# A change to a kernel

A Trainium2 kernel in Tile for eight cores. Each change is traced through the code before it is run; then its result is given, and at the end why.

## The inputs

From the reference program:

~~~python
kernel_name = 'mk_hybrid_d1_jaxref_r8_fc5d6f'
~~~

The reference program's inputs, by name, type and shape, before any split over the cores:

~~~text
L0_attn_a_x: bfloat16 [1, 2048, 128]
L0_attn_a_adaptive_scale: bfloat16 [16]
L0_attn_a_Wq: bfloat16 [1024, 128]
L0_attn_a_bq: bfloat16 [1024]
L0_attn_a_Wk: bfloat16 [1024, 128]
L0_attn_a_bk: bfloat16 [1024]
L0_attn_a_Wv: bfloat16 [1024, 128]
L0_attn_a_bv: bfloat16 [1024]
L0_attn_a_Wo: bfloat16 [128, 1024]
L0_attn_a_bo: bfloat16 [128]
L0_attn_a_gamma: bfloat16 [128]
L0_attn_a_beta: bfloat16 [128]
L0_attn_b_w_aq: bfloat16 [128, 8, 128]
L0_attn_b_w_ak: bfloat16 [128, 8, 128]
L0_attn_b_w_av: bfloat16 [128, 8, 128]
L0_attn_b_w_ao: bfloat16 [8, 128, 128]
L0_ffn_W1: bfloat16 [128, 512]
L0_ffn_b1: bfloat16 [512]
L0_ffn_W2: bfloat16 [512, 128]
L0_ffn_b2: bfloat16 [128]
~~~

## The kernel

This version passes the check below. Lines that stand in the diff are not repeated here, as marked.

~~~python
import math
import ml_dtypes
import numpy as np
import concourse.bass as bass
from concourse import masks, mybir
F32 = mybir.dt.float32
BF = mybir.dt.bfloat16
I32 = mybir.dt.int32
ACT = mybir.ActivationFunctionType
OP = mybir.AluOpType
AX = mybir.AxisListType
# ... lines 12 to 18 stand in the diff
RL_HI = math.exp(70.0)
NEG = -1e30
def input_shard_spec():
    eight = ("core_a", "core_b", "hbm")
    return {
        "L0_attn_a_Wq": (eight, None),
        "L0_attn_a_Wk": (eight, None),
        "L0_attn_a_Wv": (eight, None),
        "L0_attn_a_bq": (eight,),
        "L0_attn_a_adaptive_scale": (eight,),
        "L0_attn_b_w_aq": (None, eight, None),
        "L0_attn_b_w_ak": (None, eight, None),
        "L0_attn_b_w_av": (None, eight, None),
    }
def _rope_tables():
    half = 64
    f = np.power(10000.0, -np.arange(half, dtype=np.float64) / half)
    rad = np.arange(N, dtype=np.float64)[None, :] * f[:, None]
    c, s = np.cos(rad), np.sin(rad)
    return (
        np.concatenate([c, c], 0).astype(ml_dtypes.bfloat16),
# ... lines 40 to 45 stand in the diff
    x2 = g("L0_attn_a_x").rearrange("b n d -> (b n) d")
    out2 = out.rearrange("b n d -> (b n) d")
    cos_np, sin_np = _rope_tables()
    cos_d = nc.inline_tensor(cos_np, name="rope_cos")
    sin_d = nc.inline_tensor(sin_np, name="rope_sin")
    with (
        tc.sbuf_pool(name="cst", bufs=1) as cst,
        tc.sbuf_pool(name="big", bufs=1) as big,
        tc.sbuf_pool(name="wk", bufs=2) as wk,
        tc.sbuf_pool(name="pp", bufs=6) as pp,
        tc.psum_pool(name="ps", bufs=3) as ps,
    ):
        def s_ps():
            return ps.tile([128, 1024], F32, name="s_ps", tag="s", bufs=3)
        def m_ps(shape, dt):
            return ps.tile(shape, dt, name="m_ps", tag="m", bufs=1)
        def av_ps(shape):
            return ps.tile(shape, F32, name="av_ps", tag="av", bufs=1)
        nc.scalar.preload_act_table(ACT.Exp)
# ... lines 65 to 72 stand in the diff
        wv = cst.tile([128, 128], BF, name="wv")
        nc.scalar.dma_start(out=wkk[:], in_=g("L0_attn_a_Wk"))
        nc.scalar.dma_start(out=wq[:], in_=g("L0_attn_a_Wq"))
        nc.scalar.dma_start(out=wv[:], in_=g("L0_attn_a_Wv"))
        bq = cst.tile([128, 1], BF, name="bq")
        nc.scalar.dma_start(out=bq[:], in_=g("L0_attn_a_bq").unsqueeze(1))
        sc2 = cst.tile([128, 2], BF, name="sc2")
# ... lines 80 to 371 stand in the diff
        def gather(dst, src):
# ... lines 373 to 466 stand in the diff
~~~

## The check

Each version is built for the chip and then run in the instruction-level simulator with its race detector on. The run must end, and the outputs must be finite and agree with the reference within bounds. A version can fail by a data race, a semaphore race, a deadlock, NaN or inf, wrong values, a read of memory that it has not written, or a refusal by the build. The simulator fills memory that was never written with NaN and refuses most reads of bytes that still belong to an earlier tile. Tile gives a tile its slot at its first write; tiles of one tag take their slots in the order in which the code first writes them, while other ready work may be reordered; a deadlock over slots is found when the kernel is built. The race detector takes semaphore waits and drains, with what follows from them, as order. Queue order serves between TensorE's matmuls and transposes, except in the row-tile case below; on another engine it does not order a compute instruction's write after an earlier compute instruction's read, whatever the distance. It also counts as data races, when nothing orders them, two engines on one PSUM bank and 32-partition quadrant, reads included; two matmuls from different row tiles of one tiling mode into one bank and quadrant; and two Pool instructions in which different Q7 cores both read or both write the same 16 partitions, the cores being counted from each operand's start partition. A wait on an engine's compute instruction covers its earlier compute instructions. Most reads of SBUF or PSUM bytes last written under another tensor's name are refused, padding included.

## Change 1, to the kernel above

~~~diff
--- before.py
+++ after.py
@@ -12,7 +12,8 @@
 EPS = 1e-5
 N = 2048
 GROUPS = [list(range(8))]
-CHUNKS = [(0, 1024), (1024, 512), (1536, 512)]
+CHUNKS = [(0, 1024, 128, 1), (1024, 512, 64, 1), (1536, 256, 32, 1), (1792, 256, 128, 2)]
+LAST = len(CHUNKS) - 1
 SUB = 256
 SHIFT = 70.0
 RL_LO = math.exp(-80.0)
@@ -40,6 +41,10 @@
         np.concatenate([s, s], 0).astype(ml_dtypes.bfloat16),
     )
 def kernel(tc, ins, outs):
+    ET = mybir.EngineType
+    with tc.manual_schedule(engines={ET.PE, ET.Activation, ET.DVE, ET.Pool}):
+        _emit(tc, ins, outs)
+def _emit(tc, ins, outs):
     nc = tc.nc
     out = outs[0][:, :, :]
     g = lambda k: ins[k][tuple(slice(None) for _ in ins[k].shape)]
@@ -65,8 +70,8 @@
         xt = big.tile([128, 16, 128], BF, name="xt")
         for b in range(4):
             nc.sync.dma_start(
-                out=xt[:, 4 * b : 4 * b + 4, :],
-                in_=x2[512 * b : 512 * b + 512, :].rearrange("(p t) d -> p t d", t=4),
+                out=xt[:, 4 * b : 4 * b + 4, :].rearrange("p (k t) d -> p k t d", k=2),
+                in_=x2[512 * b : 512 * b + 512, :].rearrange("(k p t) d -> p k t d", k=2, t=2),
             )
         wq = cst.tile([128, 128], BF, name="wq")
         wkk = cst.tile([128, 128], BF, name="wkk")
@@ -80,292 +85,205 @@
         nc.scalar.dma_start(out=sc2[:], in_=g("L0_attn_a_adaptive_scale").unsqueeze(0).to_broadcast([128, 2]))
         ident = cst.tile([128, 128], BF, name="ident")
         masks.make_identity(nc, ident[:])
-        maskn = cst.tile([128, 128], BF, name="maskn")
-        nc.gpsimd.memset(maskn[:], 0.0)
-        nc.gpsimd.affine_select(out=maskn[:], in_=maskn[:], compare_op=OP.is_ge, fill=NEG, base=0, pattern=[[1, 128]], channel_multiplier=-1)
-        maskq = cst.tile([128, 128], BF, name="maskq")
-        nc.gpsimd.memset(maskq[:], 0.0)
-        nc.gpsimd.affine_select(out=maskq[:], in_=maskq[:], compare_op=OP.is_ge, fill=NEG, base=0, pattern=[[-1, 128]], channel_multiplier=1)
         half = cst.tile([128, 4], F32, name="half")
         nc.gpsimd.memset(half[:], -0.5)
-        phalf = cst.tile([128, 2], F32, name="phalf")
-        nc.gpsimd.memset(phalf[:], 0.5)
-        ones_f = cst.tile([128, 128], F32, name="ones_f")
-        nc.gpsimd.memset(ones_f[:], 1.0)
         ones_r = cst.tile([1, 128], BF, name="ones_r")
         nc.gpsimd.memset(ones_r[:], 1.0)
-        wo = cst.tile([128, 1024], BF, name="wo")
-        nc.sync.dma_start(out=wo[:], in_=g("L0_attn_a_Wo"))
-        bo = cst.tile([1, 128], BF, name="bo")
-        nc.sync.dma_start(out=bo[:], in_=g("L0_attn_a_bo").unsqueeze(0))
+        VA = big.tile([128, 16, 2, 65], BF, name="VA")
+        nc.gpsimd.memset(VA[:, :, :, 64:65], 1.0)
+        def load(name, shape, src, eng=nc.sync):
+            t = cst.tile(shape, BF, name=name)
+            eng.dma_start(out=t[:], in_=src)
+            return t
+        wo = load("wo", [128, 1024], g("L0_attn_a_Wo"))
+        bo = load("bo", [1, 128], g("L0_attn_a_bo").unsqueeze(0))
         bv = cst.tile([128, 8], BF, name="bv")
         with nc.allow_non_contiguous_dma(reason="1024 biases onto partitions, once"):
             nc.sync.dma_start(out=bv[:], in_=g("L0_attn_a_bv").rearrange("(s p) -> p s", p=128))
-        gam = cst.tile([128, 128], BF, name="gam")
-        nc.sync.dma_start(out=gam[:], in_=g("L0_attn_a_gamma").unsqueeze(0).to_broadcast([128, 128]))
-        bet = cst.tile([128, 128], BF, name="bet")
-        nc.sync.dma_start(out=bet[:], in_=g("L0_attn_a_beta").unsqueeze(0).to_broadcast([128, 128]))
-        w1 = cst.tile([128, 512], BF, name="w1")
-        nc.sync.dma_start(out=w1[:], in_=g("L0_ffn_W1"))
-        b1 = cst.tile([1, 512], BF, name="b1")
-        nc.sync.dma_start(out=b1[:], in_=g("L0_ffn_b1").unsqueeze(0))
-        w2 = cst.tile([128, 4, 128], BF, name="w2")
-        nc.sync.dma_start(out=w2[:], in_=g("L0_ffn_W2").rearrange("(i p) m -> p i m", p=128))
-        b2 = cst.tile([1, 128], BF, name="b2")
-        nc.sync.dma_start(out=b2[:], in_=g("L0_ffn_b2").unsqueeze(0))
-        waq = cst.tile([128, 128], BF, name="waq")
-        wak = cst.tile([128, 128], BF, name="wak")
-        wav = cst.tile([128, 128], BF, name="wav")
-        nc.sync.dma_start(out=waq[:], in_=g("L0_attn_b_w_aq").rearrange("m h d -> m (h d)"))
-        nc.sync.dma_start(out=wak[:], in_=g("L0_attn_b_w_ak").rearrange("m h d -> m (h d)"))
-        nc.sync.dma_start(out=wav[:], in_=g("L0_attn_b_w_av").rearrange("m h d -> m (h d)"))
-        wao = cst.tile([128, 8, 128], BF, name="wao")
-        nc.sync.dma_start(out=wao[:], in_=g("L0_attn_b_w_ao").rearrange("h d m -> d h m"))
-        cosT = big.tile([128, N], BF, name="cosT")
-        sinT = big.tile([128, N], BF, name="sinT")
-        nc.sync.dma_start(out=cosT[:], in_=cos_d[:, :])
-        nc.sync.dma_start(out=sinT[:], in_=sin_d[:, :])
         pid = nc.sync.partition_id()
         xo = []
-        for c, (t0, n) in enumerate(CHUNKS):
-            r = n // 8
-            t = cst.tile([128, 128], BF, name=f"xo{c}")
-            nc.sync.dma_start(out=t[:r, :], in_=x2[bass.ds(pid * r + t0, r), :])
+        for c, (t0, n, r, nt) in enumerate(CHUNKS):
+            t = cst.tile([128, nt, 128], BF, name=f"xo{c}")
+            if nt == 1:
+                nc.sync.dma_start(out=t[:r, 0, :], in_=x2[bass.ds(pid * r + t0, r), :])
+            else:
+                nc.sync.dma_start(out=t[:], in_=x2[t0 : t0 + n, :].rearrange("(j p) d -> p j d", p=128))
             xo.append(t)
-        def transpose_to(dst, src):
-            tp = m_ps([128, 128], BF)
-            nc.tensor.transpose(tp[:], src, ident[:])
-            nc.vector.tensor_copy(dst, tp[:])
+        gam = load("gam", [128, 128], g("L0_attn_a_gamma").unsqueeze(0).to_broadcast([128, 128]))
+        bet = load("bet", [128, 128], g("L0_attn_a_beta").unsqueeze(0).to_broadcast([128, 128]))
+        w1 = load("w1", [128, 512], g("L0_ffn_W1"))
+        b1 = load("b1", [1, 512], g("L0_ffn_b1").unsqueeze(0))
+        w2 = load("w2", [128, 4, 128], g("L0_ffn_W2").rearrange("(i p) m -> p i m", p=128))
+        b2 = load("b2", [1, 128], g("L0_ffn_b2").unsqueeze(0))
+        waq = load("waq", [128, 128], g("L0_attn_b_w_aq").rearrange("m h d -> m (h d)"))
+        wak = load("wak", [128, 128], g("L0_attn_b_w_ak").rearrange("m h d -> m (h d)"))
+        wav = load("wav", [128, 128], g("L0_attn_b_w_av").rearrange("m h d -> m (h d)"))
+        wao = load("wao", [128, 8, 128], g("L0_attn_b_w_ao").rearrange("h d m -> d h m"))
+        cosT = load("cosT", [128, N], cos_d[:, :])
+        sinT = load("sinT", [128, N], sin_d[:, :])
+        xn = big.tile([128, 16, 128], BF, name="xn")
+        xnT = big.tile([128, N], BF, name="xnT")
+        QT = big.tile([128, N], BF, name="QT")
+        KT = big.tile([128, N], BF, name="KT")
+        QB = big.tile([128, N], BF, name="QB")
+        KB = big.tile([128, N], BF, name="KB")
+        VB = big.tile([128, 16, 129], BF, name="VB")
+        zR = big.tile([128, N], BF, name="zR")
+        rlA = big.tile([128, 8, 4], F32, name="rlA")
+        rlB = big.tile([128, 8, 2], F32, name="rlB")
+        veA = big.tile([128, LAST + 2], F32, name="veA")
+        aT = [big.tile([128, c[1]], BF, name=f"aT{i}") for i, c in enumerate(CHUNKS)]
+        aR = [big.tile([128, 8, c[2] * c[3]], BF, name=f"aR{i}") for i, c in enumerate(CHUNKS)]
+        zT = [big.tile([128, c[2]], BF, name=f"zT{i}") for i, c in enumerate(CHUNKS)]
+        oT = [big.tile([128, c[1]], BF, name=f"oT{i}") for i, c in enumerate(CHUNKS)]
+        oR = [big.tile([128, 8, c[2] * c[3]], BF, name=f"oR{i}") for i, c in enumerate(CHUNKS)]
+        fS = [big.tile([128, c[3], 128], BF, name=f"fS{i}") for i, c in enumerate(CHUNKS)]
+        fR = [big.tile([128, 8, 128], BF, name=f"fR{i}") for i in range(LAST)]
+        xnO = [cst.tile([128, c[3], 128], F32, name=f"xnO{i}") for i, c in enumerate(CHUNKS)]
+        xbO = [cst.tile([128, c[3], 128], F32, name=f"xbO{i}") for i, c in enumerate(CHUNKS)]
+        x2O = [cst.tile([128, c[3], 128], F32, name=f"x2O{i}") for i, c in enumerate(CHUNKS)]
         wqT = cst.tile([128, 128], BF, name="wqT")
         wkT = cst.tile([128, 128], BF, name="wkT")
         wvT = cst.tile([128, 128], BF, name="wvT")
-        transpose_to(wkT[:], wkk[:])
-        transpose_to(wqT[:], wq[:])
-        transpose_to(wvT[:], wv[:])
+        wp = s_ps()
+        wpb = wp[:].bitcast(BF)
+        for i, w in enumerate((wkk, wq, wv)):
+            nc.tensor.transpose(wpb[:, 128 * i : 128 * i + 128], w[:], ident[:])
+        for i, d in enumerate((wkT, wqT, wvT)):
+            nc.scalar.copy(d[:], wpb[:, 128 * i : 128 * i + 128])
         asc8 = cst.tile([128, 1], F32, name="asc8")
-        nc.vector.tensor_scalar(asc8[0:64, :], sc2[0:64, 0:1], 0.125, None, op0=OP.mult)
-        nc.vector.tensor_scalar(asc8[64:128, :], sc2[64:128, 1:2], 0.125, None, op0=OP.mult)
         bqs = cst.tile([128, 1], F32, name="bqs")
-        nc.vector.tensor_tensor(bqs[:], bq[:], asc8[:], op=OP.mult)
         woT = cst.tile([128, 8, 128], BF, name="woT")
         brow = cst.tile([1, 128], BF, name="brow")
+        waqs = cst.tile([128, 128], BF, name="waqs")
+        waks = cst.tile([128, 128], BF, name="waks")
         def late_weights():
-            for i in range(8):
-                transpose_to(woT[:, i, :], wo[:, 128 * i : 128 * i + 128])
+            for k in range(2):
+                tp = m_ps([128, 4, 128], BF)
+                for i in range(4):
+                    j = 4 * k + i
+                    nc.tensor.transpose(tp[:, i, :], wo[:, 128 * j : 128 * j + 128], ident[:])
+                nc.vector.tensor_copy(woT[:, 4 * k : 4 * k + 4, :], tp[:])
+                yield
             bp = m_ps([1, 128], F32)
             for i in range(8):
                 nc.tensor.matmul(bp[:], bv[:, i : i + 1], woT[:, i, :], start=(i == 0), stop=(i == 7))
             nc.vector.tensor_tensor(brow[:], bp[:], bo[:], op=OP.add)
-        waqs = cst.tile([128, 128], BF, name="waqs")
-        waks = cst.tile([128, 128], BF, name="waks")
-        def rope_weights():
             for d, s in ((waqs, waq), (waks, wak)):
                 nc.gpsimd.tensor_scalar(d[:, 0:64], s[:, 64:128], -1.0, None, op0=OP.mult)
                 nc.gpsimd.tensor_copy(d[:, 64:128], s[:, 0:64])
-        xn = big.tile([128, 16, 128], BF, name="xn")
-        xnT = big.tile([128, N], BF, name="xnT")
-        QT = big.tile([128, N], BF, name="QT")
-        KT = big.tile([128, N], BF, name="KT")
-        VA = big.tile([128, 16, 2, 65], BF, name="VA")
-        nc.gpsimd.memset(VA[:, :, :, 64:65], 1.0)
-        def prep_block(b):
-            st = wk.tile([128, 4, 6], F32, name="st4")
+            nc.gpsimd.memset(VB[:, :, 128:129], 1.0)
+            nc.gpsimd.memset(veA[:], 0.0)
+            yield
+        ln_of = {}
+        def stats_block(b):
+            st = wk.tile([128, 4, 6], F32, name="st4", bufs=4)
             for t in range(4):
                 nc.vector.bn_stats(st[:, t, :], xt[:, 4 * b + t, :])
-            sm = wk.tile([128, 4], F32, name="sm4")
+            sm = wk.tile([128, 4], F32, name="sm4", bufs=4)
             df = wk.tile([128, 4], F32, name="df4")
             m2 = wk.tile([128, 4], F32, name="m24")
+            nc.vector.tensor_tensor(df[:], st[:, :, 1], st[:, :, 4], op=OP.subtract)
             nc.vector.tensor_tensor(m2[:], st[:, :, 2], st[:, :, 5], op=OP.add)
-            nc.vector.tensor_tensor(df[:], st[:, :, 1], st[:, :, 4], op=OP.subtract)
             nc.vector.tensor_tensor(sm[:], st[:, :, 1], st[:, :, 4], op=OP.add)
             nc.vector.tensor_tensor(df[:], df[:], df[:], op=OP.mult)
-            nc.vector.scalar_tensor_tensor(m2[:], df[:], 32.0, m2[:], op0=OP.mult, op1=OP.add)
             nc.vector.tensor_scalar(m2[:], m2[:], 1.0 / 128, EPS, op0=OP.mult, op1=OP.add)
             nc.vector.tensor_scalar(sm[:], sm[:], 0.5, None, op0=OP.mult)
-            rs = wk.tile([128, 4], F32, name="rs4")
+            nc.vector.scalar_tensor_tensor(m2[:], df[:], 0.25, m2[:], op0=OP.mult, op1=OP.add)
+            rs = wk.tile([128, 4], F32, name="rs4", bufs=4)
             nc.gpsimd.tensor_tensor(rs[:], m2[:], half[:], op=OP.pow)
+            ln_of[b] = (sm, rs)
+        def norm_block(b):
+            sm, rs = ln_of[b]
             for t in range(4):
-                nc.vector.tensor_scalar(xn[:, 4 * b + t, :], xt[:, 4 * b + t, :], sm[:, t : t + 1], rs[:, t : t + 1], op0=OP.subtract, op1=OP.mult)
+                eng = nc.vector if t < 3 else nc.gpsimd
+                eng.tensor_scalar(xn[:, 4 * b + t, :], xt[:, 4 * b + t, :], sm[:, t : t + 1], rs[:, t : t + 1], op0=OP.subtract, op1=OP.mult)
             blk = slice(512 * b, 512 * b + 512)
             tp = m_ps([128, 4, 128], BF)
             for t in range(4):
                 nc.tensor.transpose(tp[:, t, :], xn[:, 4 * b + t, :], ident[:])
             nc.scalar.copy(xnT[:, blk], tp[:].rearrange("p t f -> p (t f)"))
+        def q_evac(b, src):
+            nc.vector.tensor_scalar(QT[:, 512 * b : 512 * b + 512], src, asc8[:], bqs[:], op0=OP.mult, op1=OP.add)
+        def proj_block(b):
+            blk = slice(512 * b, 512 * b + 512)
             kq = s_ps()
             nc.tensor.matmul(kq[:, 0:512], wkT[:], xnT[:, blk], start=True, stop=True)
-            nc.tensor.matmul(kq[:, 512:1024], wqT[:], xnT[:, blk], start=True, stop=True)
+            if b == 0:
+                nc.tensor.matmul(kq[:, 512:1024], wqT[:], xnT[:, blk], start=True, stop=True)
             nc.scalar.copy(KT[:, blk], kq[:, 0:512])
-            nc.vector.tensor_scalar(QT[:, blk], kq[:, 512:1024], asc8[:], bqs[:], op0=OP.mult, op1=OP.add)
+            if b == 0:
+                q_evac(0, kq[:, 512:1024])
+        def v_block(b):
             vp = m_ps([128, 4, 2, 64], F32)
             for t in range(4):
                 nc.tensor.matmul(vp[:, t, :, :].rearrange("p h d -> p (h d)"), xnT[:, 512 * b + 128 * t : 512 * b + 128 * t + 128], wvT[:], start=True, stop=True)
             nc.vector.tensor_copy(VA[:, 4 * b : 4 * b + 4, :, 0:64], vp[:])
-        rlA = big.tile([128, 8, 4], F32, name="rlA")
-        rlB = big.tile([128, 8, 2], F32, name="rlB")
-        aT = [big.tile([128, n], BF, name=f"aT{c}") for c, (t0, n) in enumerate(CHUNKS)]
-        aR = [big.tile([128, 8, n // 8], BF, name=f"aR{c}") for c, (t0, n) in enumerate(CHUNKS)]
-        zT = [big.tile([128, n // 8], BF, name=f"zT{c}") for c, (t0, n) in enumerate(CHUNKS)]
-        zR = big.tile([128, N], BF, name="zR")
-        oT = [big.tile([128, n], BF, name=f"oT{c}") for c, (t0, n) in enumerate(CHUNKS)]
-        oR = [big.tile([128, 8, n // 8], BF, name=f"oR{c}") for c, (t0, n) in enumerate(CHUNKS)]
-        fS = [big.tile([128, 130], BF, name=f"fS{c}") for c in range(len(CHUNKS))]
-        fR = [big.tile([128, 8, 130], BF, name=f"fR{c}") for c in range(len(CHUNKS))]
-        def chunk_of(tok):
-            for c, (t0, n) in enumerate(CHUNKS):
-                if t0 <= tok < t0 + n:
-                    return c
-        def attn_a_group(s, grp, av, mT):
-            q0 = s * SUB
-            S = [s_ps(), s_ps()]
-            with tc.manual_schedule(engines={mybir.EngineType.PE}):
-                for kl in range(4):
-                    kt = 4 * grp + kl
-                    for h in range(2):
-                        hs = slice(64 * h, 64 * h + 64)
-                        o = S[h][:, kl * SUB : kl * SUB + SUB]
-                        nc.tensor.matmul(o, KT[hs, 128 * kt : 128 * kt + 128], QT[hs, q0 : q0 + SUB], start=True, stop=mT is None)
-                        if mT is not None:
-                            for j in range(2):
-                                r = h * 16 + 2 * s + j
-                                nc.tensor.matmul(o[:, 128 * j : 128 * j + 128], ident[0:32, r : r + 1].to_broadcast([32, 128]), mT[:], start=False, stop=True, skip_group_check=True)
-            for h in range(2):
-                P = pp.tile([128, 4, SUB], BF, name="pA", tag="p")
-                bias = -SHIFT if mT is None else 0.0
-                nc.scalar.activation(P[:].rearrange("p a b -> p (a b)"), S[h][:], ACT.Exp, bias=bias)
-                for kl in range(4):
-                    kt = 4 * grp + kl
-                    for j in range(2):
-                        nc.tensor.matmul(
-                            av[:, 2 * j + h, :], P[:, kl, 128 * j : 128 * j + 128], VA[:, kt, h, :],
-                            start=(kt == 0 and h == 0 and j == 0), stop=(kt == 15), skip_group_check=True,
-                        )
-        def attn_a_sub(s, mT=None, before=None):
-            av = av_ps([128, 4, 65])
-            for grp in range(4):
-                if before:
-                    before(grp)
-                attn_a_group(s, grp, av, mT)
-            nc.vector.reciprocal(rlA[:, s, :], av[:, :, 64])
-            at = wk.tile([128, 4, 64], BF, name="at")
-            nc.vector.tensor_tensor(at[:], av[:, :, 0:64], rlA[:, s, :].unsqueeze(2).to_broadcast([128, 4, 64]), op=OP.mult)
-            tp = m_ps([128, 2, 128], BF)
-            for j in range(2):
-                nc.tensor.transpose(tp[:, j, :], at[:, 2 * j : 2 * j + 2, :].rearrange("p a d -> p (a d)"), ident[:])
-            c = chunk_of(s * SUB)
-            l0 = (s // 2) * 512 - CHUNKS[c][0]
-            dst = aT[c][:, l0 : l0 + 512].rearrange("p (a t) -> p t a", t=4)
-            t0 = 2 * (s % 2)
-            nc.vector.tensor_copy(dst[:, t0 : t0 + 2, :], tp[:])
-        def pieces(s):
-            lst = [(kt, 0, 256) for kt in range(2 * s)]
-            lst += [(2 * s, 0, 256), (2 * s + 1, 128, 128)]
-            return lst
-        def attn_b_sub(s, mT=None):
-            q0 = s * SUB
-            av = av_ps([128, 2, 129])
-            lst = pieces(s)
-            first = True
-            while lst:
-                cur, lst = lst[:4], lst[4:]
-                S = s_ps()
-                w = 0
-                for kt, qo, n in cur:
-                    o = S[:, w : w + n]
-                    diag = kt >= 2 * s
-                    nc.tensor.matmul(o, KB[:, 128 * kt : 128 * kt + 128], QB[:, q0 + qo : q0 + qo + n], start=True, stop=not diag and mT is None, skip_group_check=True)
-                    if diag:
-                        nc.tensor.matmul(o[:, 0:128], ident[:], maskn[:], start=False, stop=mT is None, skip_group_check=True)
-                    if mT is not None:
-                        for j in range(n // 128):
-                            r = 2 * s + qo // 128 + j
-                            nc.tensor.matmul(o[:, 128 * j : 128 * j + 128], ident[0:16, r : r + 1].to_broadcast([16, 128]), mT[:], start=False, stop=True, skip_group_check=True)
-                    w += n
-                P = pp.tile([128, 1024], BF, name="pB", tag="p")
-                nc.scalar.activation(P[:, 0:w], S[:, 0:w], ACT.Exp, scale=1.0 / 128)
-                w = 0
-                for kt, qo, n in cur:
-                    for j in range(n // 128):
-                        qt = qo // 128 + j
-                        nc.tensor.matmul(av[:, qt, :], P[:, w : w + 128], VB[:, kt, :], start=first, stop=(kt == 2 * s + qt), skip_group_check=True)
-                        first = False
-                        w += 128
-            nc.vector.reciprocal(rlB[:, s, :], av[:, :, 128])
-            ot = wk.tile([128, 2, 128], BF, name="ot")
-            nc.vector.tensor_tensor(ot[:], av[:, :, 0:128], rlB[:, s, :].unsqueeze(2).to_broadcast([128, 2, 128]), op=OP.mult)
-            tp = m_ps([128, 2, 128], BF)
-            for j in range(2):
-                nc.tensor.transpose(tp[:, j, :], ot[:, j, :], ident[:])
-            c = chunk_of(q0)
-            l0 = q0 - CHUNKS[c][0]
-            nc.vector.tensor_copy(oT[c][:, l0 : l0 + 256], tp[:].rearrange("p a b -> p (a b)"))
-        def ln_rows(dst, src, r):
-            st = wk.tile([128, 6], F32, name="st")
-            mv = wk.tile([128, 2], F32, name="mv")
-            ve = wk.tile([128, 1], F32, name="ve")
-            rs = wk.tile([128, 1], F32, name="rs")
-            nc.vector.bn_stats(st[:r, :], src)
-            nc.vector.bn_aggr(mv[:r, :], st[:r, :])
-            nc.vector.tensor_scalar(ve[:r, :], mv[:r, 1:2], EPS, None, op0=OP.add)
-            nc.gpsimd.tensor_tensor(rs[:r, :], ve[:r, :], half[:r, 0:1], op=OP.pow)
-            nc.vector.tensor_scalar(dst, src, mv[:r, 0:1], rs[:r, :], op0=OP.subtract, op1=OP.mult)
-        def to_T(dst, src, r):
-            tp = m_ps([128, 128], BF)
-            nc.tensor.transpose(tp[:, :r], src, ident[:r, :r])
-            nc.vector.tensor_copy(dst, tp[:, :r])
-        def ffn(dst, src, r):
-            nx = wk.tile([128, 128], BF, name="nx")
-            ln_rows(nx[:r, :], src, r)
-            nxT = wk.tile([128, 128], BF, name="nxT")
-            to_T(nxT[:, :r], nx[:r, :], r)
-            hp = m_ps([128, 4, 128], F32)
+        def late_q(b):
+            qp = m_ps([128, 512], F32)
+            nc.tensor.matmul(qp[:], wqT[:], xnT[:, 512 * b : 512 * b + 512], start=True, stop=True)
+            q_evac(b, qp[:])
+            yield
+        def rstd(src, r, nt, keep=None):
+            st = wk.tile([128, nt, 6], F32, name=f"st{nt}")
+            mv = wk.tile([128, nt, 2], F32, name=f"mv{nt}", bufs=4)
+            for j in range(nt):
+                nc.vector.bn_stats(st[:r, j, :], src[:r, j, :])
+            for j in range(nt):
+                nc.vector.bn_aggr(mv[:r, j, :], st[:r, j, :])
+            ve = wk.tile([128, nt], F32, name=f"ve{nt}") if keep is None else keep
+            nc.vector.tensor_scalar(ve[:r, :], mv[:r, :, 1], EPS, None, op0=OP.add)
+            rs = wk.tile([128, nt], F32, name=f"rs{nt}", bufs=4)
+            nc.gpsimd.tensor_tensor(rs[:r, :], ve[:r, :], half[:r, 0:nt], op=OP.pow)
+            return mv, rs
+        def normalize(dst, src, ln, r, nt):
+            mv, rs = ln
+            for j in range(nt):
+                nc.vector.tensor_scalar(dst[:r, j, :], src[:r, j, :], mv[:r, j, 0:1], rs[:r, j : j + 1], op0=OP.subtract, op1=OP.mult)
+        def to_T(dst, src, r, nt):
+            tp = m_ps([128, nt * r], BF)
+            for j in range(nt):
+                nc.tensor.transpose(tp[:, r * j : r * j + r], src[:r, j, :], ident[:r, :r])
+            nc.vector.tensor_copy(dst, tp[:])
+        def rows(name, nt, dt=F32):
+            return wk.tile([128, nt, 128], dt, name=f"{name}{nt}")
+        def ffn(dst, src, ln, r, nt):
+            w = r * nt
+            nx = rows("nx", nt, BF)
+            normalize(nx, src, ln, r, nt)
+            nxT = wk.tile([128, 256], BF, name="nxT")
+            to_T(nxT[:, :w], nx, r, nt)
+            yield
+            hp = s_ps() if nt > 1 else m_ps([128, 512], F32)
             for i in range(4):
-                nc.tensor.matmul(hp[:, i, :r], b1[:, 128 * i : 128 * i + 128], ones_r[:, :r], start=True, stop=False, skip_group_check=True)
-                nc.tensor.matmul(hp[:, i, :r], w1[:, 128 * i : 128 * i + 128], nxT[:, :r], start=False, stop=True, skip_group_check=True)
-            hT = wk.tile([128, 4, 128], BF, name="hT")
-            nc.vector.tensor_scalar(hT[:, :, :r], hp[:, :, :r], 0.0, None, op0=OP.max)
-            fp = m_ps([128, 128], F32)
-            nc.tensor.matmul(fp[:r, :], ones_r[:, :r], b2[:], start=True, stop=False)
-            for i in range(4):
-                nc.tensor.matmul(fp[:r, :], hT[:, i, :r], w2[:, i, :], start=False, stop=(i == 3))
-            nc.vector.tensor_tensor(dst, fp[:r, :], src, op=OP.add)
-        xnO = [cst.tile([128, 128], F32, name=f"xnO{c}") for c in range(len(CHUNKS))]
-        xbO = [cst.tile([128, 128], F32, name=f"xbO{c}") for c in range(len(CHUNKS))]
-        x2O = [cst.tile([128, 128], F32, name=f"x2O{c}") for c in range(len(CHUNKS))]
+                o = hp[:, w * i : w * i + w]
+                for j in range(nt):
+                    nc.tensor.matmul(o[:, r * j : r * j + r], b1[:, 128 * i : 128 * i + 128], ones_r[:, :r], start=True, stop=False, skip_group_check=True)
+                    nc.tensor.matmul(o[:, r * j : r * j + r], w1[:, 128 * i : 128 * i + 128], nxT[:, r * j : r * j + r], start=False, stop=True, skip_group_check=True)
+            hT = wk.tile([128, 4, 256], BF, name="hT")
+            nc.vector.tensor_scalar(hT[:, :, :w], hp[:, 0 : 4 * w].rearrange("p (i w) -> p i w", i=4), 0.0, None, op0=OP.max)
+            yield
+            fp = m_ps([128, nt, 128], F32)
+            for j in range(nt):
+                nc.tensor.matmul(fp[:r, j, :], ones_r[:, :r], b2[:], start=True, stop=False, skip_group_check=True)
+                for i in range(4):
+                    nc.tensor.matmul(fp[:r, j, :], hT[:, i, r * j : r * j + r], w2[:, i, :], start=False, stop=(i == 3), skip_group_check=True)
+            nc.vector.tensor_tensor(dst[:r, :, :], fp[:r, :, :], src[:r, :, :], op=OP.add)
         def own_rows(c):
-            r = CHUNKS[c][1] // 8
-            ln_rows(xnO[c][:r, :], xo[c][:r, :], r)
-            nc.gpsimd.tensor_tensor(xbO[c][:r, :], xo[c][:r, :], bet[:r, :], op=OP.add)
-        def post_a(c):
-            r = CHUNKS[c][1] // 8
-            yp = m_ps([128, 128], F32)
-            nc.tensor.matmul(yp[:r, :], ones_r[:, :r], brow[:], start=True, stop=False)
-            for i in range(8):
-                nc.tensor.matmul(yp[:r, :], aR[c][:, i, :], woT[:, i, :], start=False, stop=(i == 7))
-            y = wk.tile([128, 128], F32, name="y")
-            nc.vector.tensor_tensor(y[:r, :], yp[:r, :], xnO[c][:r, :], op=OP.add)
-            t = wk.tile([128, 128], F32, name="t")
-            ln_rows(t[:r, :], y[:r, :], r)
-            nc.vector.tensor_tensor(t[:r, :], t[:r, :], gam[:r, :], op=OP.mult)
-            x1 = wk.tile([128, 128], F32, name="x1")
-            nc.vector.tensor_tensor(x1[:r, :], t[:r, :], xbO[c][:r, :], op=OP.add)
-            ffn(x2O[c][:r, :], x1[:r, :], r)
-            z = wk.tile([128, 128], BF, name="z")
-            ln_rows(z[:r, :], x2O[c][:r, :], r)
-            to_T(zT[c][:], z[:r, :], r)
-        def post_b(c, last):
-            r = CHUNKS[c][1] // 8
-            rp = m_ps([128, 128], F32)
-            for i in range(8):
-                nc.tensor.matmul(rp[:r, :], oR[c][:, i, :], wao[:, i, :], start=(i == 0), stop=(i == 7))
-            x3 = wk.tile([128, 128], F32, name="x3")
-            nc.vector.tensor_tensor(x3[:r, :], rp[:r, :], x2O[c][:r, :], op=OP.add)
-            ffn(fS[c][:r, 0:128], x3[:r, :], r)
-            if last is not None:
-                nc.vector.tensor_copy(fS[c][:r, 128:129], last[:r, :])
-            else:
-                nc.vector.memset(fS[c][:r, 128:129], 0.0)
-            nc.vector.memset(fS[c][:r, 129:130], 0.0)
-        def a2a(dst, src, r):
+            t0, n, r, nt = CHUNKS[c]
+            ln = rstd(xo[c], r, nt)
+            normalize(xnO[c], xo[c], ln, r, nt)
+            nc.gpsimd.tensor_tensor(xbO[c][:r, :, :], xo[c][:r, :, :], bet[:r, :].unsqueeze(1).to_broadcast([r, nt, 128]), op=OP.add)
+            yield
+        def mix(dst, res, recv, w, bias, r, nt):
+            p = m_ps([128, nt, 128], F32)
+            for j in range(nt):
+                if bias is not None:
+                    nc.tensor.matmul(p[:r, j, :], ones_r[:, :r], bias[:], start=True, stop=False, skip_group_check=True)
+                for i in range(8):
+                    nc.tensor.matmul(p[:r, j, :], recv[:, i, r * j : r * j + r], w[:, i, :], start=(i == 0 and bias is None), stop=(i == 7), skip_group_check=True)
+            nc.vector.tensor_tensor(dst[:r, :, :], p[:r, :, :], res[:r, :, :], op=OP.add)
+        def a2a(dst, src):
             with tc.collective(replica_groups=GROUPS, shared_outs=[dst], sems=1) as cc:
                 inc = cc.remote_dma_broadcast_einops(dst, src, remote_sem=cc.sems[0], rearrange="R p S f -> S p R f")
                 cc.wait_inc(cc.sems[0], inc, acquire=[dst])
@@ -373,94 +291,230 @@
             with tc.collective(replica_groups=GROUPS, shared_outs=[dst], sems=1) as cc:
                 inc = cc.remote_dma_broadcast_einops(dst, src, remote_sem=cc.sems[0], repeat="R p f -> S p R f")
                 cc.wait_inc(cc.sems[0], inc, acquire=[dst])
-        def a2a_a(c):
-            a2a(aR[c][:], aT[c][:].rearrange("p (s r) -> p s r", s=8), CHUNKS[c][1] // 8)
-        def a2a_b(c):
-            a2a(oR[c][:], oT[c][:].rearrange("p (s r) -> p s r", s=8), CHUNKS[c][1] // 8)
-        def gather_z(c):
-            t0, n = CHUNKS[c]
-            gather(zR[:, t0 : t0 + n].rearrange("p (s r) -> p s r", s=8), zT[c][:])
-        def gather_out(c):
-            t0, n = CHUNKS[c]
-            r = n // 8
-            gather(fR[c][:r, :, :], fS[c][:r, :])
-            nc.sync.dma_start(out=out2[t0 : t0 + n, :].rearrange("(s r) d -> r s d", s=8), in_=fR[c][:r, :, 0:128])
-        QB = big.tile([128, N], BF, name="QB")
-        KB = big.tile([128, N], BF, name="KB")
-        VB = big.tile([128, 16, 129], BF, name="VB")
-        nc.gpsimd.memset(VB[:, :, 128:129], 1.0)
-        def prep_b(c):
-            t0, n = CHUNKS[c]
-            for b0 in range(t0, t0 + n, 512):
-                blk = slice(b0, b0 + 512)
-                for dst, w, ws in ((KB, wak, waks), (QB, waq, waqs)):
-                    p = s_ps()
-                    nc.tensor.matmul(p[:, 0:512], w[:], zR[:, blk], start=True, stop=True)
-                    nc.tensor.matmul(p[:, 512:1024], ws[:], zR[:, blk], start=True, stop=True)
-                    t1 = wk.tile([128, 512], BF, name="t1")
-                    t2 = wk.tile([128, 512], BF, name="t2")
-                    nc.vector.tensor_tensor(t1[:], p[:, 0:512], cosT[:, blk], op=OP.mult)
-                    nc.vector.tensor_tensor(t2[:], p[:, 512:1024], sinT[:, blk], op=OP.mult)
-                    nc.vector.tensor_tensor(dst[:, blk], t1[:], t2[:], op=OP.add)
-                vp = s_ps()
-                for t in range(4):
-                    nc.tensor.matmul(vp[:, 128 * t : 128 * t + 128], zR[:, b0 + 128 * t : b0 + 128 * t + 128], wav[:], start=True, stop=True)
-                nc.vector.tensor_copy(VB[:, b0 // 128 : b0 // 128 + 4, 0:128], vp[:, 0:512].rearrange("p (t d) -> p t d", t=4))
-        def check():
-            cnt = wk.tile([128, 2], F32, name="cnt")
-            t1 = wk.tile([128, 48], F32, name="ck1")
-            for i, (rl, n) in enumerate(((rlA[:].rearrange("p a b -> p (a b)"), 32), (rlB[:].rearrange("p a b -> p (a b)"), 16))):
-                nc.vector.tensor_scalar(t1[:, 0:n], rl, RL_LO, None, op0=OP.is_ge)
-                nc.vector.scalar_tensor_tensor(t1[:, 0:n], rl, RL_HI, t1[:, 0:n], op0=OP.is_le, op1=OP.mult, accum_out=cnt[:, i : i + 1])
-            tot = m_ps([128, 2], F32)
-            nc.tensor.matmul(tot[:], ones_f[:], cnt[:], start=True, stop=True)
-            ts = wk.tile([128, 1], F32, name="ts")
-            nc.vector.reduce_sum(ts[:], tot[:], axis=AX.X)
-            bad = wk.tile([128, 1], F32, name="bad")
-            nc.vector.tensor_scalar(bad[:], ts[:], 128.0 * 48 - 0.5, None, op0=OP.is_lt)
-            return bad
-        head_done = []
-        def before0(grp):
-            prep_block(grp)
-        attn_a_sub(0, before=before0)
-        late_weights()
-        for c in range(len(CHUNKS)):
-            own_rows(c)
-        rope_weights()
-        attn_a_sub(1)
-        attn_a_sub(2)
-        attn_a_sub(3)
-        a2a_a(0)
-        attn_a_sub(4)
-        post_a(0)
-        gather_z(0)
-        attn_a_sub(5)
-        a2a_a(1)
-        prep_b(0)
-        attn_a_sub(6)
-        post_a(1)
-        gather_z(1)
-        attn_a_sub(7)
-        a2a_a(2)
-        prep_b(1)
-        attn_b_sub(0)
-        attn_b_sub(1)
-        attn_b_sub(2)
-        post_a(2)
-        gather_z(2)
-        attn_b_sub(3)
-        a2a_b(0)
-        attn_b_sub(4)
-        attn_b_sub(5)
-        a2a_b(1)
-        prep_b(2)
-        post_b(0, None)
-        gather_out(0)
-        attn_b_sub(6)
-        post_b(1, None)
-        gather_out(1)
-        attn_b_sub(7)
-        bad = check()
-        a2a_b(2)
-        post_b(2, bad)
-        gather_out(2)
+        def exchange(dst, src, c):
+            if c == LAST:
+                gather(dst[:], src[:])
+            else:
+                a2a(dst[:], src[:].rearrange("p (s r) -> p s r", s=8))
+        def chain_a(c):
+            t0, n, r, nt = CHUNKS[c]
+            exchange(aR[c], aT[c], c)
+            yield
+            yield
+            y = rows("y", nt)
+            mix(y, xnO[c], aR[c], woT, brow, r, nt)
+            ln = rstd(y, r, nt, keep=veA[:, c : c + nt])
+            yield
+            t = rows("t", nt)
+            normalize(t, y, ln, r, nt)
+            nc.vector.tensor_tensor(t[:r, :, :], t[:r, :, :], gam[:r, :].unsqueeze(1).to_broadcast([r, nt, 128]), op=OP.mult)
+            x1 = rows("x1", nt)
+            nc.vector.tensor_tensor(x1[:r, :, :], t[:r, :, :], xbO[c][:r, :, :], op=OP.add)
+            ln = rstd(x1, r, nt)
+            yield
+            yield from ffn(x2O[c], x1, ln, r, nt)
+            ln = rstd(x2O[c], r, nt)
+            yield
+            z = rows("z", nt, BF)
+            normalize(z, x2O[c], ln, r, nt)
+            if c == LAST:
+                to_T(zR[:, t0 : t0 + n], z, r, nt)
+            else:
+                to_T(zT[c][:], z, r, nt)
+                gather(zR[:, t0 : t0 + n].rearrange("p (s r) -> p s r", s=8), zT[c][:])
+                yield
+            yield
+            for b0 in range(t0, t0 + n, 256):
+                yield from prep_b(b0)
+        def prep_b(b0):
+            blk = slice(b0, b0 + 256)
+            for dst, w, ws in ((QB, waq, waqs), (KB, wak, waks)):
+                p = m_ps([128, 2, 256], F32)
+                nc.tensor.matmul(p[:, 0, :], w[:], zR[:, blk], start=True, stop=True)
+                nc.tensor.matmul(p[:, 1, :], ws[:], zR[:, blk], start=True, stop=True)
+                t1 = wk.tile([128, 256], BF, name="t1")
+                t2 = wk.tile([128, 256], BF, name="t2")
+                nc.vector.tensor_tensor(t1[:], p[:, 0, :], cosT[:, blk], op=OP.mult)
+                nc.vector.tensor_tensor(t2[:], p[:, 1, :], sinT[:, blk], op=OP.mult)
+                nc.vector.tensor_tensor(dst[:, blk], t1[:], t2[:], op=OP.add)
+                yield
+            vp = m_ps([128, 2, 128], F32)
+            for t in range(2):
+                nc.tensor.matmul(vp[:, t, :], zR[:, b0 + 128 * t : b0 + 128 * t + 128], wav[:], start=True, stop=True)
+            nc.vector.tensor_copy(VB[:, b0 // 128 : b0 // 128 + 2, 0:128], vp[:])
+            yield
+        def chain_b(c):
+            t0, n, r, nt = CHUNKS[c]
+            exchange(oR[c], oT[c], c)
+            yield
+            yield
+            x3 = rows("x3", nt)
+            mix(x3, x2O[c], oR[c], wao, None, r, nt)
+            ln = rstd(x3, r, nt)
+            yield
+            yield from ffn(fS[c], x3, ln, r, nt)
+            if c == LAST:
+                nc.sync.dma_start(out=out2[t0 : t0 + n, :].rearrange("(j p) d -> p j d", p=128), in_=fS[c][:])
+            else:
+                gather(fR[c][:r, :, :], fS[c][:r, 0, :])
+                nc.sync.dma_start(out=out2[t0 : t0 + n, :].rearrange("(s r) d -> r s d", s=8), in_=fR[c][:r, :, :])
+        def chunk_of(tok):
+            for c, (t0, n, r, nt) in enumerate(CHUNKS):
+                if t0 <= tok < t0 + n:
+                    return c
+        av_now = {}
+        class UnitA:
+            def __init__(self, s, grp):
+                self.s, self.grp, self.last = s, grp, grp == 3
+                self.n = 2
+            def scores(self):
+                q0 = self.s * SUB
+                self.S = [s_ps(), s_ps()]
+                for kl in range(4):
+                    kt = 4 * self.grp + kl
+                    for h in range(2):
+                        hs = slice(64 * h, 64 * h + 64)
+                        nc.tensor.matmul(self.S[h][:, kl * SUB : kl * SUB + SUB], KT[hs, 128 * kt : 128 * kt + 128], QT[hs, q0 : q0 + SUB], start=True, stop=True)
+            def exps(self):
+                self.P = []
+                for h in range(2):
+                    P = pp.tile([128, 4, SUB], BF, name="pA", tag="p")
+                    nc.scalar.activation(P[:].rearrange("p a b -> p (a b)"), self.S[h][:], ACT.Exp, bias=-SHIFT)
+                    self.P.append(P)
+            def values(self, h):
+                if self.grp == 0 and h == 0:
+                    av_now["a"] = av_ps([128, 4, 65])
+                av = av_now["a"]
+                for kl in range(4):
+                    kt = 4 * self.grp + kl
+                    for j in range(2):
+                        nc.tensor.matmul(av[:, 2 * j + h, :], self.P[h][:, kl, 128 * j : 128 * j + 128], VA[:, kt, h, :],
+                                         start=(kt == 0 and h == 0 and j == 0), stop=(kt == 15), skip_group_check=True)
+            def finish(self):
+                s, av = self.s, av_now["a"]
+                nc.vector.reciprocal(rlA[:, s, :], av[:, :, 64])
+                at = wk.tile([128, 4, 64], BF, name="at")
+                nc.vector.tensor_tensor(at[:], av[:, :, 0:64], rlA[:, s, :].unsqueeze(2).to_broadcast([128, 4, 64]), op=OP.mult)
+                yield
+                tp = m_ps([128, 2, 128], BF)
+                for j in range(2):
+                    nc.tensor.transpose(tp[:, j, :], at[:, 2 * j : 2 * j + 2, :].rearrange("p a d -> p (a d)"), ident[:])
+                c = chunk_of(s * SUB)
+                l0 = s * SUB - CHUNKS[c][0]
+                nc.vector.tensor_copy(aT[c][:, l0 : l0 + SUB].rearrange("p (a t) -> p t a", t=2), tp[:])
+        class UnitB:
+            def __init__(self, s, cur, first, last):
+                self.s, self.cur, self.first, self.last = s, cur, first, last
+                self.n = 1
+            def scores(self):
+                s, q0 = self.s, self.s * SUB
+                self.S = s_ps()
+                w = 0
+                for kt, qo, n in self.cur:
+                    o = self.S[:, w : w + n]
+                    diag = kt >= 2 * s
+                    nc.tensor.matmul(o, KB[:, 128 * kt : 128 * kt + 128], QB[:, q0 + qo : q0 + qo + n], start=True, stop=not diag, skip_group_check=True)
+                    if diag:
+                        nc.tensor.matmul(o[:, 0:128], ident[:], maskn[:], start=False, stop=True, skip_group_check=True)
+                    w += n
+                self.w = w
+            def exps(self):
+                self.P = pp.tile([128, 1024], BF, name="pB", tag="p")
+                nc.scalar.activation(self.P[:, 0 : self.w], self.S[:, 0 : self.w], ACT.Exp, scale=1.0 / 128)
+            def values(self, h):
+                if self.first:
+                    av_now["b"] = av_ps([128, 2, 129])
+                av, first, w = av_now["b"], self.first, 0
+                for kt, qo, n in self.cur:
+                    for j in range(n // 128):
+                        qt = qo // 128 + j
+                        nc.tensor.matmul(av[:, qt, :], self.P[:, w : w + 128], VB[:, kt, :], start=first, stop=(kt == 2 * self.s + qt), skip_group_check=True)
+                        first = False
+                        w += 128
+            def finish(self):
+                s, av = self.s, av_now["b"]
+                nc.vector.reciprocal(rlB[:, s, :], av[:, :, 128])
+                ot = wk.tile([128, 2, 128], BF, name="ot")
+                nc.vector.tensor_tensor(ot[:], av[:, :, 0:128], rlB[:, s, :].unsqueeze(2).to_broadcast([128, 2, 128]), op=OP.mult)
+                yield
+                tp = m_ps([128, 2, 128], BF)
+                for j in range(2):
+                    nc.tensor.transpose(tp[:, j, :], ot[:, j, :], ident[:])
+                c = chunk_of(s * SUB)
+                l0 = s * SUB - CHUNKS[c][0]
+                nc.vector.tensor_copy(oT[c][:, l0 : l0 + SUB], tp[:].rearrange("p a b -> p (a b)"))
+        def units_b(s):
+            lst = [(kt, 0, 256) for kt in range(2 * s)] + [(2 * s, 0, 256), (2 * s + 1, 128, 128)]
+            groups = [lst[i : i + 4] for i in range(0, len(lst), 4)]
+            return [UnitB(s, cur, i == 0, i == len(groups) - 1) for i, cur in enumerate(groups)]
+        maskn = cst.tile([128, 128], BF, name="maskn")
+        tasks = []
+        done = set()
+        def step(k=1):
+            for _ in range(k):
+                while tasks:
+                    key, gen = tasks[0]
+                    try:
+                        next(gen)
+                        break
+                    except StopIteration:
+                        tasks.pop(0)
+                        done.add(key)
+        def drain(key):
+            while any(k == key for k, _ in tasks):
+                step()
+        def finish_then(unit, kind):
+            yield from unit.finish()
+            c = chunk_of(unit.s * SUB)
+            if (unit.s + 1) * SUB == CHUNKS[c][0] + CHUNKS[c][1]:
+                yield from (chain_a if kind == "a" else chain_b)(c)
+        stats_block(0)
+        nc.vector.tensor_scalar(asc8[0:64, :], sc2[0:64, 0:1], 0.125, None, op0=OP.mult)
+        nc.vector.tensor_scalar(asc8[64:128, :], sc2[64:128, 1:2], 0.125, None, op0=OP.mult)
+        nc.vector.tensor_tensor(bqs[:], bq[:], asc8[:], op=OP.mult)
+        stats_block(1)
+        norm_block(0)
+        proj_block(0)
+        seq = [UnitA(s, grp) for s in range(8) for grp in range(4)]
+        nA = len(seq)
+        for s in range(8):
+            seq += units_b(s)
+        fins = []
+        seq[0].scores()
+        for u, unit in enumerate(seq):
+            unit.exps()
+            nxt = seq[u + 1] if u + 1 < len(seq) else None
+            if u < 3:
+                if u + 2 < 4:
+                    stats_block(u + 2)
+                norm_block(u + 1)
+                proj_block(u + 1)
+            if nxt is not None:
+                if isinstance(nxt, UnitB):
+                    drain(("a", chunk_of(nxt.s * SUB)))
+                nxt.scores()
+            if u < 4:
+                v_block(u)
+            for h in range(unit.n):
+                if u >= 4:
+                    if fins:
+                        fins.pop(0)()
+                    else:
+                        step(1 if u < nA - 4 else 2)
+                unit.values(h)
+            if unit.last:
+                kind = "a" if u < nA else "b"
+                gen = finish_then(unit, kind)
+                next(gen)
+                c = chunk_of(unit.s * SUB)
+                tasks.append(((kind, c), gen))
+            if u == 3:
+                nc.gpsimd.memset(maskn[:], 0.0)
+                nc.gpsimd.affine_select(out=maskn[:], in_=maskn[:], compare_op=OP.is_ge, fill=NEG, base=0, pattern=[[1, 128]], channel_multiplier=-1)
+                for b in range(1, 4):
+                    tasks.append((("q", b), late_q(b)))
+                tasks.append((("w", 0), late_weights()))
+                for c in range(LAST + 1):
+                    tasks.append((("o", c), own_rows(c)))
+        while tasks:
+            step()
~~~

### Trace

1. The diff, hunk by hunk.
 - Constants: `CHUNKS` gets four entries (t0, n, r, nt), and `LAST` = 3.
 - `kernel` wraps `_emit` in `tc.manual_schedule` for PE, Activation, DVE and Pool, so those four engines keep emission order.
 - `xt` load: tokens are permuted as (k p t) with k=2, t=2.
 - Setup: some masks and ones are removed, `load` helper, most `big`/`cst` tiles hoisted, weight transposes share one `s` tile, `late_weights` becomes a generator.
 - Compute: LN helpers and `mix` for nt tiles, `ffn`, `chain_a`, `chain_b` and `prep_b` as generators. `m` tag (1 bank), `s` tag (3 x 2 banks), `av` tag (1 bank), `wk` tags with 2 slots by default.
 - Driver: `UnitA`/`UnitB`, a FIFO list `tasks`, `step`, `drain`, and a loop over 32 A units and then the B units.
 - The sentinel `check` and the columns 128:130 of `fS` are removed.

2. Token permutation. Slot 4b+2k+t, partition p holds token 512b+256k+2p+t. Sub-block s uses columns 256s+128t+p, which is token 256s+2p+t. `UnitA.finish` writes `aT[c][:, l0 : l0 + SUB].rearrange("p (a t) -> p t a", t=2)`, the same map. Keys are permuted alike in `KT` and `VA`, and A has no mask. Closed.

3. LN arithmetic. Before: (M2 + 32 df²)/128 + EPS. Now M2/128 + EPS, then `0.25` df². 32/128 = 0.25. Closed.

4. PSUM size: `s` 3 x 4 KiB, `m` 2 KiB, `av` 2 KiB make 16 KiB, all eight banks. `hp = s_ps() if nt > 1` needs 4 x 256 fp32 = 4 KiB, which fits; with nt=1 it needs at most 4 x 128 fp32 = 2 KiB.

5. Accumulation flags. Do the repeated `start=True` matmuls in one bank clear a live group? In `mix`, `ffn` and the B scores each group ends before the next start, and the Trainium skill's PSUM page says a first matmul clears bits, not data. In `av` only the first matmul starts; the others find clear bits on disjoint columns and overwrite. Closed.

6. Row tiles. A scores use rows 0-63 for h=0 and 64-127 for h=1, into the separate tiles `S[0]` and `S[1]`, hence separate banks. Closed.

7. New reads against writers. `maskn` is filled at u=3 and first read by B scores. `VA[..., 64:65]` is memset before `v_block`. `veA[:, c:c+nt]` for c=3 is 3:5 of width 5. `rows("t", nt)` yields names "t1"/"t2", also used in `prep_b`; a shared tag is sized to the larger tile, each use starts and ends in one segment, and each tile is written before it is read. Closed.

8. QT timing. After u=3, `tasks` = [fin A0, q1, q2, q3, w, o0..o3]. Each `step` stops at one yield. u=4 does two steps: A0's rest then q1; q2. u=5: q3, w. Scores for s=2 (u=8) are emitted in iteration 7, so q1 precedes them. Closed.

9. Tiles held across yields. `at` (2 slots) is written in the first segment of `UnitA.finish` and read by PE in the second, which waits in the FIFO. Could a third `at` be written before the first is read?
 - fin1 and fin2 clear at u=9 and u=12.
 - chain_a(0) starts at u=16: seven yields up to `rstd(x2O)`, one for the z gather, one more, then 4 blocks x 3 in `prep_b`: 21 yields. At two steps per unit, u=16..25 gives 20, and the first step of u=26 gives the 21st.
 - `at` of s=4 (u=19) and s=5 (u=23) wait. The second step of u=26 runs both second segments. `at` of s=6 is written at u=27. It fits, with one unit to spare.

10. The rest of A. At u=26 chain_a(1) makes its first yield, at u=27 two more. u=28..30 give 4 steps each, 12, so its 15 yields (9 + 2 x 3) end with u=30. u=31 gives 4: fin6 with the exchange of chain_a(2), then its yields 2, 3, 4. At the end of u=31, fin7, which leads to chain_a(3), is appended. `drain(("a", 0))` has nothing left to do.

11. The same question for `ot`. `UnitB.finish` does `ot = wk.tile([128, 2, 128], BF, name="ot")`, DVE writes it, then `yield`, then `nc.tensor.transpose(tp[:, j, :], ot[:, j, :], ident[:])`. `wk` has bufs=2 and no override is given here.
 - `units_b` gives 1, 1, 2, 2, 3, 3, 4, 4 units for s=0..7. Last units: s0 u=32, s1 u=33, s2 u=35, s3 u=37.
 - So `ot` is first written at the ends of u=32, u=33 and u=35. The third write needs the slot of s0.
 - B units have n=1 and take `step(1 if u < nA - 4 else 2)`, that is 2 steps each: u=32..35 gives 8 steps.
 - chain_a(2) has 12 yields, 4 done, so its remaining 8 use all of them.
 - Ahead of b0 still stands ("a", 3): fin7's second segment, then exchange, yield, mix, normalize, two in `ffn`, rstd, z, and three in `prep_b`, 11 yields. Even with chain_a(2) gone, 8 steps could not finish it.

12. Could `drain` clear it? It runs for `nxt` a UnitB with key ("a", chunk of nxt.s). For s=0..3 the chunk is 0 and for s=4, 5 it is 1, both finished. Chunk 2 comes with s=6 and chunk 3 with s=7, all after u=35. `fins` is never filled. So nothing lets b0 run before the third `ot`.

13. Does the third write wait on something that itself waits? DVE's write of the third `ot` needs PE's transposes of the s0 `ot`. Those are emitted after chain_a(3). Before them in PE order stand the values of u=36, whose first act is `av_now["b"] = av_ps([128, 2, 129])`. That tag has one slot, held by the s2 `av`, whose last reader is the very DVE multiply into the third `ot`. DVE waits on PE and PE on DVE.

14. Could the scheduler lift the transposes of b0 ahead? `manual_schedule` names PE, DVE, Activation and Pool, so emission order holds on both engines of the cycle. Nor can the DVE work of chain_a(3) pass the blocked multiply. The cycle is in the slot graph itself and needs no timing.

15. Other places, briefly. `aR[3]` is [128, 8, 256] and receives `aT[3]` [128, 256] by `gather`, so shapes agree; output rows cover 1024+512+256+256 = 2048. `P` takes 2 of 6 slots per A unit, all read in the same iteration. No Pool operand in the printed code starts off partition 0.

16. Weighing. Numerics, PSUM banks and first writes close. The `at` rotation just fits, but the `ot` rotation needs a third slot at the end of u=35 while both earlier tiles wait behind chain_a(3). That cycle is present on every schedule, and a deadlock over slots is found when the kernel is built, before any simulated value. The forecast is a deadlock.

Verdict before the run: it deadlocks (chance of passing: 4 in 100).

### Result

The version deadlocked.

~~~text
concourse.bass_interp.DeadlockException: Deadlock detected!
Tile ot_1936 (needed by I-1937, InstTensorTensor from kernel.py::438) is waiting for a slot of tag 'ot' (without tag= or offset=, a tile's tag is its name) of pool 'wk' (bufs=2); all of that tag's slots are held by ot_1845, ot_1887.
Tile av_ps_1955 (needed by I-1956, InstMatmult from kernel.py::431) is waiting for a slot of tag 'av' of pool 'ps' (bufs=1); all of that tag's slots are held by av_ps_1904.
If the tiles on a line above must be live at the same time, raise bufs= for their tag or give some of them another tag.
Core 0, ins I-1950, InstTensorCopy from kernel.py::404 deadlocked waiting for instruction I-1937, InstTensorTensor from kernel.py::438 to start in instruction I-1950
Core 0, ins I-1953, InstRemoteDMABroadcastHostgenTriggerAnt from kernel.py::292 deadlocked waiting for instruction I-1950, InstTensorCopy from kernel.py::404 to complete in instruction I-1953
Core 0, ins I-1954, InstRemoteWaitInc from kernel.py::293 deadlocked waiting for instruction I-1953, InstRemoteDMABroadcastHostgenTriggerAnt from kernel.py::292 to complete in instruction I-1954
Core 0, ins I-1957, InstMatmult from kernel.py::431 deadlocked waiting for instruction I-1956, InstMatmult from kernel.py::431 to start in instruction I-1957
Core 0, ins I-1958, InstMatmult from kernel.py::431 deadlocked waiting for instruction I-1957, InstMatmult from kernel.py::431 to start in instruction I-1958
Core 0, ins I-1960, InstMatmult from kernel.py::4
~~~

## Trying a fix

Step 11 found this fault. `ot_1936`, the sub-block 2 tile, wants a slot of `wk` (bufs=2) held by `ot_1845` and `ot_1887`, those of sub-blocks 0 and 1. `av_ps_1955` is step 13's other half, blocked by `av_ps_1904`. The message is cut.

~~~diff
--- before.py
+++ after.py
@@ -435,5 +435,5 @@
                 s, av = self.s, av_now["b"]
                 nc.vector.reciprocal(rlB[:, s, :], av[:, :, 128])
-                ot = wk.tile([128, 2, 128], BF, name="ot")
+                ot = wk.tile([128, 2, 128], BF, name="ot", bufs=6)
                 nc.vector.tensor_tensor(ot[:], av[:, :, 0:128], rlB[:, s, :].unsqueeze(2).to_broadcast([128, 2, 128]), op=OP.mult)
                 yield
~~~

`ot` is written after u=32, 33, 35, 37 and 40. Chain_a(3) gives its eleventh yield at u=41, and the next step transposes all five, before the sixth write at u=43. Six slots hold them with one spare, costing 2 KiB more per partition. `at` never needs a third. The remaining risk is a race or wrong value in the exchanges that the deadlock hid. Chance of passing: 77 in 100.

The patched version passed the check.

The pass confirms that the tag's size was the fault. The patch cures it: order is unchanged, and the price is 2 KiB per partition. The forecast's "the next step transposes all five" is false. That step at u=41 transposes sub-blocks 0 to 3, then yields at the exchange of `chain_b(0)`. Sub-block 4 follows at u=44, so the peak is still five. No smaller size was tried, and the patched version was not run on a chip.

## Why change 1 failed

The message gives the first half of the rule: a tile waits until a slot of its tag is free. The other half is how Tile works: a slot is free only after every access to the tile that holds it, its readers included. With emission order kept on an engine, a reader emitted there behind work that needs the blocked write can never free it, unless another slot of the tag comes free first. So here `bufs` has to cover every `ot` written before the oldest one's transposes are emitted. The original kernel emitted the transposes straight after the multiply, so two slots were enough.

On a chip. The build stops while the instructions are being ordered, so no program exists and nothing reaches a chip.

The trace in hindsight. Steps 11 to 13 decided it, and the recount agrees: 21, 15, 12 and 11 yields for the four A chains, and last units u=32, 33, 35 and 37 for B sub-blocks 0 to 3. Step 14 rests on how the builder treats `manual_schedule`; the message supports it, with I-1950 waiting for I-1937 to start. The trace stopped counting at the third `ot`, where the build stops. A repair by slots has to count on: sub-block 4 adds a fifth at u=40, before the first transposes at u=41. That the `at` rotation fits, in step 9, agrees with the pass of the patched version, which leaves `at` at two slots. That pass shows no second fault.

To carry over. When a change splits a tile's write and its read across a yield and queues the rest behind other work, count how many writes of that tag come before the first read is emitted and compare with `bufs`. Then check whether the emission order that frees the slot stands behind the blocked write. To repair it by slots, carry the count past the first blocked write to the peak.
